# A change to a kernel

A Trainium2 kernel in Tile. Each change is traced through the code before it is run; then its result is given, and at the end why.

## The inputs

From the reference program:

~~~python
kernel_name = 'mk_metaformer_d1_conv_nchw256_00edd8'
~~~

The reference program's inputs, by name, type and shape:

~~~text
x: float32 [4, 256, 32, 32]
L0_conv_norm_w: float32 [256]
L0_conv_norm_b: float32 [256]
L0_conv_skip_scale: float32 [1]
L0_conv_m_inw: float32 [4, 256, 64]
L0_conv_m_convw: float32 [4, 128, 4]
L0_conv_m_convb: float32 [4, 128]
L0_conv_m_xpw: float32 [4, 36, 128]
L0_conv_m_dtw: float32 [4, 128, 4]
L0_conv_m_dtb: float32 [4, 128]
L0_conv_m_alog: float32 [4, 128, 16]
L0_conv_m_d: float32 [4, 128]
L0_conv_m_outw: float32 [4, 64, 128]
L0_conv_qdw_w: float32 [4, 64, 3]
L0_conv_qdw_b: float32 [4]
L0_conv_qpw_w: float32 [4, 4, 1]
L0_conv_qpw_b: float32 [4]
L0_conv_rdw_w: float32 [256, 1, 3]
L0_conv_rdw_b: float32 [256]
L0_conv_rpw_w: float32 [256, 256, 1]
L0_conv_rpw_b: float32 [256]
L0_conv_fdw_w: float32 [512, 1, 3]
L0_conv_fdw_b: float32 [512]
L0_conv_fpw_w: float32 [256, 512, 1]
L0_conv_fpw_b: float32 [256]
L0_conv_lc_w: float32 [256, 1, 3]
L0_conv_lc_b: float32 [256]
L0_conv_attn_inw: float32 [768, 256]
L0_conv_attn_inb: float32 [768]
L0_conv_attn_outw: float32 [256, 256]
L0_conv_attn_outb: float32 [256]
L0_conv_lgn_w: float32 [256]
L0_conv_lgn_b: float32 [256]
L0_conv_fc_w: float32 [256, 512]
L0_conv_fc_b: float32 [256]
L0_conv_dwc_w: float32 [256, 1, 3, 3]
L0_conv_dwc_b: float32 [256]
L0_conv_proj_w: float32 [256, 256]
L0_conv_proj_b: float32 [256]
L0_ffn_Wg: float32 [256, 8]
L0_ffn_bg: float32 [8]
L0_ffn_W1: float32 [8, 256, 1024]
L0_ffn_b1: float32 [8, 1024]
L0_ffn_W2: float32 [8, 1024, 256]
L0_ffn_b2: float32 [8, 256]
~~~

## The kernel

This version passes the check below. Parts that the changes do not touch are left out, as marked.

~~~python
from contextlib import ExitStack
import concourse.bass as bass
import concourse.tile as tile
from concourse import mybir
from concourse.bass import ds, ts
from concourse.masks import make_identity
from concourse._compat import with_exitstack
F32 = mybir.dt.float32
AF = mybir.ActivationFunctionType
ALU = mybir.AluOpType
AX = mybir.AxisListType
P = 128
C = 256
NC2 = C // P
HH = WW = 32
N = HH * WW
HALF = 512
NB, DM, DIN, DS, DTR, KC = 4, 64, 128, 16, 4, 4
NHEAD, HD = 8, 32
NE, DFF = 8, 1024
NHC = DFF // P
_VECS = [
# ... lines 23 to 28 left out
_AT = {}
# ... lines 30 to 33 left out
NCOL = _ncol
SPAN = 1e18
LOG_EXP = "natural_log_exp_and_others"
@with_exitstack
def kernel_body(ctx: ExitStack, tc: tile.TileContext, *args):
    nc = tc.nc
    B = args[0].shape[0]
    fpool = ctx.enter_context(tc.tile_pool(name="flag", bufs=1))
    sums = fpool.tile([P, 2, B * 4], F32, name="sums")
    bad = fpool.tile([1, 1], mybir.dt.int32, name="bad")
    network(tc, *args, sums=sums, bad=bad)
    again = nc.values_load(
        bad[0:1, 0:1], min_val=0, max_val=1, skip_runtime_bounds_check_because="0 or 1"
    )
    with tc.If(again > 0):
        network(tc, *args)
# ... lines 50 to 77 left out
):
    nc = tc.nc
    shifted = sums is None
    B = x.shape[0]
    cpool = ctx.enter_context(tc.tile_pool(name="consts", bufs=1))
    psum = ctx.enter_context(tc.tile_pool(name="psum", bufs=8, space=bass.MemoryType.PSUM))
    def ps_tile(name):
        return psum.tile([P, HALF], F32, tag="ps", name=name)
    dram = ctx.enter_context(tc.tile_pool(name="x1_dram", bufs=1, space=bass.MemoryType.DRAM))
    XD = [dram.tile([P, NC2, N], F32, name=f"XD_{b}") for b in range(B)]
    XL = [dram.tile([P, NC2, N], F32, name=f"XL_{b}") for b in range(B)]
    V = cpool.tile([P, NCOL], F32, name="V")
    nc.scalar.dma_start(V, vecs)
    def col(name, i=0, rows=slice(0, P)):
        at = _AT[name] + i
        return V[rows, at : at + 1]
    ident = cpool.tile([P, P], F32, name="ident")
    make_identity(nc, ident)
    ones_mean = cpool.tile([P, P], F32, name="ones_mean")
    nc.gpsimd.memset(ones_mean, 1.0 / C)
    eps6 = cpool.tile([P, 1], F32, name="eps6")
    nc.gpsimd.memset(eps6, 1e-6)
    eps5 = cpool.tile([P, 1], F32, name="eps5")
    nc.gpsimd.memset(eps5, 1e-5)
    eps11 = cpool.tile([P, 1], F32, name="eps11")
    nc.gpsimd.memset(eps11, 1e-11)
    one = cpool.tile([P, 1], F32, name="one")
    nc.gpsimd.memset(one, 1.0)
    experts = Experts(
        ctx, tc, psum, XD, V[:, _AT["b1"] : _AT["b1"] + NE * NHC], ident, eps5, ones_mean, Wg, bg,
        W1, W2, b2, out,
    )
    with tc.tile_pool(name="w_conv", bufs=1) as wp, tc.tile_pool(
        name="act8", bufs=8
    ) as act8, tc.tile_pool(name="act4", bufs=7) as act4, tc.tile_pool(
        name="act2", bufs=17
    ) as act2, tc.tile_pool(name="steps", bufs=2) as actd, tc.tile_pool(
        name="steps4", bufs=6
    ) as acts, tc.tile_pool(name="rows", bufs=3) as actc, tc.tile_pool(
        name="small", bufs=1
    ) as small, tc.tile_pool(
        name="spread", bufs=2, space=bass.MemoryType.DRAM
    ) as spread:
        def load(ap, name, eng):
            t = wp.tile(list(ap.shape), F32, name=name)
            eng.dma_start(t, ap)
            return t
# ... lines 125 to 131 left out
        wqkT_s = wp.tile([P, NC2, 4, P], F32, name="wqkT_s")
# ... lines 133 to 138 left out
        qk_b = wp.tile([P, 4], F32, name="qk_b")
# ... lines 140 to 148 left out
        vb = wp.tile([P, NC2], F32, name="vb")
        nc.scalar.dma_start(vb, vbias.rearrange("a (c p) -> p (a c)", p=P))
        ob = wp.tile([P, NC2], F32, name="ob")
# ... lines 152 to 161 left out
        prb = wp.tile([P, NC2], F32, name="prb")
        prp = ps_tile("prp")
        for co in range(NC2):
            for ci in range(NC2):
                nc.tensor.matmul(
                    prp[:, co : co + 1], projT_s[:, ci, ts(co, P)], col("norm_b", ci),
                    start=(ci == 0), stop=(ci == NC2 - 1),
                )
# ... lines 170 to 172 left out
        for ci in range(NC2):
            nc.vector.tensor_scalar(
                projT_s[:, ci, :], projT_s[:, ci, :], col("norm_w", ci), None, ALU.mult
            )
        fcm = wp.tile([P, 2 * NC2, 1], F32, name="fcm")
# ... lines 178 to 182 left out
        fcb = wp.tile([P, NC2], F32, name="fcb")
        fbp = ps_tile("fbp")
        for c in range(NC2):
            nc.tensor.matmul(
                fbp[:, 0:1], ones_mean, col("fc_b", c), start=(c == 0), stop=(c == NC2 - 1)
            )
        nc.vector.tensor_tensor(
# ... lines 190 to 193 left out
        GD, GS = DIN // 32, DS // 4
        states = [ts(i, 32) for i in range(4)]
        quads = wp.tile([P, 32], F32, name="quads")
        nc.vector.tensor_reduce(quads, ident.rearrange("p (s g) -> p g s", s=4), AX.X, ALU.add)
        A = wp.tile([P, GD, NB, GS], F32, name="A")
        inwk = wp.tile([P, NC2, KC, DIN], F32, name="inwk")
        wdt = wp.tile([P, NB, DIN], F32, name="wdt")
        al = act4.tile([P, GD, NB * DS], F32, tag="a4", name="al")
# ... lines 202 to 204 left out
        dtw_s = act4.tile([DTR, NB, DIN], F32, tag="a4", name="dtw_s")
        nc.scalar.dma_start(dtw_s, dtwT)
        def weights():
            for n in range(NB):
                r = slice((n % 2) * DM, (n % 2) * DM + DM)
                diag = a2(f"diag_{n}").rearrange("p (k d) -> p k d", k=KC)
                at = _AT["convw"] + n * KC
                nc.vector.tensor_tensor(
                    diag, ident.rearrange("p (a d) -> p a d", a=1).to_broadcast([P, KC, P]),
                    V[:, at : at + KC].rearrange("p (k a) -> p k a", a=1).to_broadcast([P, KC, P]),
                    ALU.mult,
                )
                taps = ps(f"taps_{n}")
                nc.tensor.matmul(
                    taps, ones, diag.rearrange("p k d -> p (k d)"), start=True, stop=True
                )
                yield 1
                nc.vector.tensor_tensor(
                    inwk[r, n // 2], taps[r].rearrange("p (k d) -> p k d", k=KC),
                    inwT_s[r, n // 2, 0:DIN].rearrange("p (a d) -> p a d", a=1)
                    .to_broadcast([DM, KC, DIN]),
                    ALU.mult,
                )
            for n in range(NB):
                xp = ps(f"xpw_{n}")
                nc.tensor.transpose(xp[0:DTR, 0:P], xpwT_s[:, n, 0:DTR], ident)
                xpw = a2(f"xpw_s_{n}", DTR)
                nc.scalar.copy(xpw[:, 0:P], xp[0:DTR, 0:P])
                yield 1
                wd = ps(f"wd_{n}")
                nc.tensor.matmul(wd[:, 0:P], xpw[:, 0:P], dtw_s[:, n, :], start=True, stop=True)
                nc.scalar.copy(wdt[:, n, :], wd[:, 0:P])
# ... lines 237 to 246 left out
        def ps(name):
            return psum.tile([P, HALF], F32, tag="ps", name=name)
        def a8(name):
            return act8.tile([P, NC2, N], F32, tag="a8", name=name)
        def a8_padded(name):
            t = act8.tile([P, NC2, N + 2], F32, tag="a8", name=name)
            nc.gpsimd.memset(t[:, :, 0:1], 0.0)
            nc.gpsimd.memset(t[:, :, N + 1 : N + 2], 0.0)
            return t
        def a4(name):
            return act4.tile([P, N], F32, tag="a4", name=name)
        def a2(name, rows=P):
            return act2.tile([rows, HALF], F32, tag="a2", name=name)
        def half(h):
            return ts(h, HALF)
        def log_exp():
            nc.scalar.preload_act_table_set(LOG_EXP)
        def root(r, var, eps, scale=1.0):
            nc.scalar.activation(r, var, AF.Ln, bias=eps, scale=scale)
            nc.scalar.activation(r, r, AF.Exp, scale=-0.5)
        def product(name, w, co, chunks):
            out = ps(name)
            for ci, chunk in enumerate(chunks):
                nc.tensor.matmul(
                    out, w[:, ci, ts(co, P)], chunk, start=(ci == 0), stop=(ci == len(chunks) - 1)
                )
            return out
        def column_mean(name, chunks):
            out = ps(name)
            for ci, chunk in enumerate(chunks):
                nc.tensor.matmul(
                    out, ones_mean, chunk, start=(ci == 0), stop=(ci == len(chunks) - 1)
                )
            return out
        def in_turn(items, make, use, lag=2):
            made = []
            for at in range(len(items) + lag):
                if at >= lag:
                    use(items[at - lag], made[at - lag])
                if at < len(items):
                    made.append(make(items[at]))
                yield 1
        CO_H = [(co, h) for co in range(NC2) for h in range(2)]
        def depthwise3(dst, c, src, c_src, w, wi, bias):
            nc.scalar.activation(
                dst[:, c, :], src[:, c_src, 0:N], AF.Identity, bias=bias, scale=col(w, 3 * wi)
            )
            yield 1
            for k in (1, 2):
                nc.vector.scalar_tensor_tensor(
                    dst[:, c, :], src[:, c_src, k : k + N], col(w, 3 * wi + k), dst[:, c, :],
                    ALU.mult, ALU.add,
                )
                yield 1
        def depthwise3_pe(name, dst, src, w, at, bias):
            diags = []
            def diagonals(c):
                for k in range(3):
                    diags.append(small.tile([P, P], F32, tag="diag", name=f"dg_{name}_{c}_{k}", bufs=4))
                    nc.scalar.activation(
                        diags[-1], ident, AF.Copy, scale=col(w, 3 * (at + c) + k)
                    )
            def taps(item):
                c, h = item
                out = ps(f"{name}_{c}_{h}")
                for k in range(3):
                    nc.tensor.matmul(
                        out, diags[3 * c + k], src[:, c, ds(k + h * HALF, HALF)],
                        start=(k == 0), stop=(k == 2),
                    )
                if item == (0, 1):
                    diagonals(1)
                return out
            diagonals(0)
            yield 1
            yield from in_turn(
                CO_H, taps,
                lambda item, out: nc.scalar.activation(
                    dst[:, item[0], half(item[1])], out, AF.Identity, bias=col(bias, at + item[0])
                ),
            )
        LEFT = KC - 1
        def edge(d):
            return slice(max(0, -d), HH - max(0, d)), slice(max(0, d), HH - max(0, -d))
        XN, XM = {}, {}
        def normalised(b):
            xn = XN[b] = act8.tile([P, NC2, N + LEFT], F32, tag="a8", name=f"xn_{b}")
            nc.gpsimd.memset(xn[:, :, 0:LEFT], 0.0)
            def part(c, h):
                return xn[:, c, ds(LEFT + h * HALF, HALF)]
            nc.sync.dma_start(xn[:, :, LEFT:], x[b].rearrange("(c p) n -> p c n", p=P))
            yield 4
            def centre(h, mean):
                for c in range(NC2):
                    nc.vector.tensor_tensor(part(c, h), part(c, h), mean, ALU.subtract)
# ... lines 342 to 346 left out
            for h in range(2):
# ... lines 348 to 354 left out
                yield 1
                root(r2[:, half(h)], var, eps11, scale=1.0 + 1e-5)
                yield 1
            for c in range(NC2):
# ... lines 359 to 364 left out
                nc.gpsimd.tensor_scalar(
                    xn[:, c, LEFT:], xn[:, c, LEFT:], col("norm_w", c), col("norm_b", c),
                    ALU.mult, ALU.add,
                )
                yield 1
        T = {}
        LEAD = 3
        NSTEP = GS * GD
        def where(n):
            return n // 2, slice((n % 2) * DM, (n % 2) * DM + DM)
        def project_u(b, n, h):
            c, rows = where(n)
            up = T[b, n, h, "up"] = ps(f"up_{b}_{n}_{h}")
            for k in range(KC):
                nc.tensor.matmul(
                    up, inwk[rows, c, k, :], XN[b][rows, c, ds(k + h * HALF, HALF)],
                    start=(k == 0), stop=(k == KC - 1),
                )
        def project_z(b, n, h):
            c, rows = where(n)
            zp = T[b, n, h, "zp"] = ps(f"zp_{b}_{n}_{h}")
            nc.tensor.matmul(
                zp, inwT_s[rows, c, ts(1, DIN)], XN[b][rows, c, ds(LEFT + h * HALF, HALF)],
                start=True, stop=True,
            )
        def copy_z(b, n, h):
            if h == 0:
                T[b, n, "z"] = a4(f"z_{b}_{n}")
            nc.scalar.copy(T[b, n, "z"][:, half(h)], T[b, n, h, "zp"])
        def silu(b, n):
            u = T[b, n, "u"] = a4(f"u_{b}_{n}")
            for h in range(2):
                nc.scalar.activation(
                    u[:, half(h)], T[b, n, h, "up"], AF.Silu, bias=col("convb", n)
                )
            for at in T.pop("z", []) + [(b, n, "z")]:
                nc.scalar.activation(T[at], T[at], AF.Silu)
            log_exp()
        def project_dt(b, n, h):
            dtp = T[b, n, h, "dtp"] = ps(f"dtp_{b}_{n}_{h}")
            nc.tensor.matmul(
                dtp, wdt[:, n, :], T[b, n, "u"][:, half(h)], start=True, stop=True
            )
        def softplus(b, n, h):
            dtp = T[b, n, h, "dtp"]
            low = T[b, n, h, "low"] = a2(f"low_{b}_{n}_{h}")
            over = T[b, n, h, "over"] = a2(f"over_{b}_{n}_{h}")
            nc.scalar.activation(low, dtp, AF.Abs, bias=col("dtb", n))
            nc.scalar.activation(over, dtp, AF.Relu, bias=col("dtb", n))
            nc.scalar.activation(low, low, AF.Exp, scale=-1.0)
            nc.scalar.activation(low, low, AF.Ln, bias=one)
        def sum_dt(b, n, h):
            both = T[b, n, h, "dt"] = actd.tile([P, 2, HALF], F32, tag="dt", name=f"dt_{b}_{n}_{h}")
            nc.gpsimd.tensor_tensor(both[:, 0, :], T[b, n, h, "low"], T[b, n, h, "over"], ALU.add)
        def times_u(b, n, h):
            both = T[b, n, h, "dt"]
            nc.gpsimd.tensor_tensor(
                both[:, 1, :], both[:, 0, :], T[b, n, "u"][:, half(h)], ALU.mult
            )
        def spread_dt(b, n, h, g):
            t = T[b, n, h, "dts", g] = acts.tile(
                [P, 2, HALF], F32, tag="dts", name=f"dts_{b}_{n}_{h}_{g}"
            )
            for r in states:
                nc.sync.dma_start(t[r], T[b, n, h, "dt"][ts(g, 32)])
        def project_c(b, n, h):
            cp = T[b, n, h, "cp"] = ps(f"cp_{b}_{n}_{h}")
            nc.tensor.matmul(
                cp[0:DS], xpwT_s[:, n, DTR + DS :], T[b, n, "u"][:, half(h)], start=True, stop=True
            )
        def copy_c(b, n, h):
            c_rows = a2(f"c_{b}_{n}_{h}", DS)
            nc.scalar.copy(c_rows, T[b, n, h, "cp"][0:DS])
            cd = T[b, n, h, "cd"] = spread.tile([DS, HALF], F32, tag="cd", name=f"cd_{b}_{n}_{h}")
            nc.sync.dma_start(cd, c_rows)
        def spread_c(b, n, h, q):
            t = T[b, n, h, "cs", q] = actc.tile([P, HALF], F32, tag="cs", name=f"cs_{b}_{n}_{h}_{q}")
            for i, r in enumerate(states):
                s = 4 * q + i
                nc.sync.dma_start(t[r], T[b, n, h, "cd"][s : s + 1, :].to_broadcast([32, HALF]))
        def spread_b(b, n, h, q):
            bs = T[b, n, h, "bs", q] = ps(f"bs_{b}_{n}_{h}_{q}")
            for i, r in enumerate(states):
                s = DTR + 4 * q + i
                nc.tensor.matmul(
                    bs[r], xpwT_s[:, n, s : s + 1].to_broadcast([P, 32]),
                    T[b, n, "u"][:, half(h)], start=True, stop=True,
                )
        def decay(b, n, h, i):
            q, g = divmod(i, GD)
            dA = T[b, n, h, "dA", i] = a2(f"dA_{b}_{n}_{h}_{i}")
            nc.scalar.activation(
                dA, T[b, n, h, "dts", g][:, 0, :], AF.Exp, scale=A[:, g, n, q : q + 1]
            )
        def step(b, n, h, i):
            q, g = divmod(i, GD)
            dBu = ps(f"dBu_{b}_{n}_{h}_{i}")
            nc.vector.tensor_tensor(
                dBu, T[b, n, h, "dts", g][:, 1, :], T[b, n, h, "bs", q], ALU.mult
            )
            hs = T[b, n, h, "hs", i] = a2(f"hs_{b}_{n}_{h}_{i}")
            if h == 0 and i == 0:
                T[b, n, "last"] = small.tile([P, NSTEP], F32, tag="last", name=f"last_{b}_{n}", bufs=2)
            last = T[b, n, "last"][:, i : i + 1]
            nc.vector.tensor_tensor_scan(
                hs, T[b, n, h, "dA", i], dBu, 0.0 if h == 0 else last, ALU.mult, ALU.add
            )
            if h == 0:
                nc.gpsimd.tensor_copy(last, hs[:, HALF - 1 : HALF])
            nc.gpsimd.tensor_tensor(hs, hs, T[b, n, h, "cs", q], ALU.mult)
        def sums_of(b, n, h, q):
            if q == 0:
                T[b, n, h, "yp"] = ps(f"yp_{b}_{n}_{h}")
            for g in range(GD):
                nc.tensor.matmul(
                    T[b, n, h, "yp"][ts(g, 32)], quads, T[b, n, h, "hs", q * GD + g],
                    start=(q == 0), stop=(q == GS - 1),
                )
        def gather(b, n, h):
            y = T[b, n, h, "y"] = a2(f"y_{b}_{n}_{h}")
            nc.vector.scalar_tensor_tensor(
                y, T[b, n, "u"][:, half(h)], col("dskip", n), T[b, n, h, "yp"], ALU.mult, ALU.add
            )
            nc.gpsimd.tensor_tensor(y, y, T[b, n, "z"][:, half(h)], ALU.mult)
        def project_out(b, n, h):
            _, rows = where(n)
            op = T[b, n, h, "op"] = ps(f"op_{b}_{n}_{h}")
            nc.tensor.matmul(op[rows], moutT_s[:, n, :], T[b, n, h, "y"], start=True, stop=True)
        def add_skip(b, n, h):
            c, rows = where(n)
            if n == 0 and h == 0:
                XM[b] = a8_padded(f"xm_{b}")
            nc.vector.scalar_tensor_tensor(
                XM[b][rows, c, ds(1 + h * HALF, HALF)], XN[b][rows, c, ds(LEFT + h * HALF, HALF)],
                col("skip", 0, rows), T[b, n, h, "op"][rows], ALU.mult, ALU.add,
            )
        before = {
# ... lines 502 to 516 left out
        def first_part():
# ... lines 518 to 520 left out
            for h in range(2):
                nc.scalar.activation(
                    u[:, half(h)], T[0, 0, h, "up"], AF.Silu, bias=col("convb", 0)
                )
            log_exp()
# ... lines 526 to 542 left out
        def scan(at, i, stop):
            b, n, h = parts[at]
            q, g = divmod(i, GD)
            if at > 0:
                for what, *args in before.get(i, ()):
                    if parts[at - 1] not in finished:
                        what(*parts[at - 1], *args)
            if at + 1 < len(parts):
                for what, *args in behind.get(i, ()):
                    if what is not spread_b or not stop:
                        what(*parts[at + 1], *args)
            nb, nn = (b, n + 1) if n + 1 < NB else (b + 1, 0)
            if nb < B:
                for what, *args in group[h].get(i, ()):
# ... lines 557 to 564 left out
            if ahead < NSTEP:
                decay(b, n, h, ahead)
            elif at + 1 < len(parts) and not stop:
                decay(*parts[at + 1], ahead - NSTEP)
            step(b, n, h, i)
        finished = set()
        def finish_part(at):
            part = parts[at]
            finished.add(part)
            sums_of(*part, GS - 1)
            yield 1
            gather(*part)
            yield 2
            project_out(*part)
            yield 1
            add_skip(*part)
            yield 1
        def resume(at):
            spread_b(*parts[at], 0)
            for i in range(LEAD):
                decay(*parts[at], i)
        XM2 = {}
        def convolutions(b):
# ... lines 588 to 596 left out
            for h in range(2):
                qd.append(ps(f"qd_{b}_{h}"))
                for i in range(6):
                    c, k = divmod(i, 3)
                    nc.tensor.matmul(
                        qd[h][0:NB], qdwT_s[:, c, k, :], xm[:, c, ds(k + h * HALF, HALF)],
# ... lines 603 to 606 left out
            for h in range(2):
                yield 1 - h
                qs.append(a2(f"qs_{b}_{h}", NB))
                nc.scalar.activation(
                    qs[h], qd[h][0:NB], AF.Identity, bias=col("qdw_b", 0, slice(0, NB))
                )
            yield 1
            def gate(c):
                gp = []
                for h in range(2):
                    gp.append(ps(f"gp_{b}_{c}_{h}"))
                    nc.tensor.matmul(
                        gp[h], qpwT_s[:, ts(c, P)], qs[h], start=True, stop=True
                    )
                return gp
            gs = []
            def sigmoid(c, gp):
                gs.append(a4(f"g_{b}_{c}"))
                for h in range(2):
                    nc.scalar.activation(
                        gs[c][:, half(h)], gp[h], AF.Sigmoid, bias=col("qpw_b", c)
                    )
                log_exp()
# ... lines 630 to 636 left out
            def residual(at, r):
                co, h = at
                inner = xm[:, co, ds(1 + h * HALF, HALF)]
                nc.vector.scalar_tensor_tensor(inner, r, col("rpw_b", co), inner, ALU.add, ALU.add)
            yield from in_turn(
                CO_H, lambda at: product(
# ... lines 643 to 648 left out
            def mixed(at, r):
                co, h = at
                inner = xl[:, co, ds(1 + h * HALF, HALF)]
                nc.vector.scalar_tensor_tensor(inner, r, col("fpw_b", co), inner, ALU.add, ALU.add)
            yield from in_turn(
                CO_H, lambda at: product(
# ... lines 655 to 659 left out
        def largest(b, g, q, k):
            each = small.tile([P, 4, N // P, 2], F32, tag="each", name=f"each_{b}_{g}")
            for i in range(4):
                r = ts(i, HD)
                for qt in range(N // P):
                    for h in range(2):
                        sp = ps(f"sp_{b}_{g}_{i}_{qt}_{h}")
                        nc.tensor.matmul(
                            sp, q[r, ts(qt, P)], k[r, half(h)], start=True, stop=True
                        )
                        nc.vector.tensor_reduce(
                            each[:, i, qt, h : h + 1], sp, AX.X, ALU.max, negate=True
                        )
            mneg = small.tile([P, 4 * N // P, 1], F32, tag="mneg", name=f"mneg_{b}_{g}")
            nc.vector.tensor_reduce(
                mneg, each.rearrange("p i t h -> p (i t) h"), AX.X, ALU.min
            )
            tp = ps(f"mT_{b}_{g}")
            nc.tensor.transpose(tp[0 : 4 * N // P, 0:P], mneg.rearrange("p i a -> p (i a)"), ident)
            mT = small.tile([4 * N // P, P], F32, tag="mT", name=f"mT_{b}_{g}")
            nc.scalar.copy(mT, tp[0 : 4 * N // P, 0:P])
# ... lines 681 to 687 left out
        OT, XLOC, QKV = {}, {}, {}
        NK = N // P
        def prepared(b):
            xm2 = XM2[b]
            v8 = a8(f"v8_{b}").rearrange("p c (t x) -> p (c t) x", x=C)
            def values(t2):
                vp = ps(f"vp_{b}_{t2}")
                for t in range(2):
                    for ci in range(NC2):
                        nc.tensor.matmul(
                            vp[:, ts(t, C)], xm2[:, ci, ds(1 + (2 * t2 + t) * P, P)],
                            wvT_s[:, ci, :], start=(ci == 0), stop=(ci == NC2 - 1),
                        )
                return vp
# ... lines 702 to 710 left out
            yield from in_turn(
# ... lines 712 to 716 left out
                lambda at, r: nc.scalar.activation(
                    qk[at[0]][:, at[1], half(at[2])], r, AF.Identity,
                    bias=qk_b[:, 2 * at[1] + at[0] : 2 * at[1] + at[0] + 1],
                ),
            )
        def attention(b):
            v8, qk = QKV.pop(b)
            rows = [
                largest(b, g, qk[g][:, 0, :], qk[g][:, 1, :]) if shifted else None
                for g in range(2)
            ]
            yield 1
            steps = [(g, h, kt) for g in range(2) for h in range(2) for kt in range(NK)]
            def logits(g, h, kt):
                q, k = qk[g][:, 0, :], qk[g][:, 1, :]
                sts = [ps(f"st_{b}_{g}_{h}_{kt}_{i}") for i in range(4)]
                for i in range(4):
                    r = ts(i, HD)
# ... lines 735 to 743 left out
                for i in range(4):
                    nc.scalar.activation(es[i], sts[i], AF.Exp, scale=1.0 / HD**0.5)
                return es
            ahead = logits(*steps[0])
            pairs, accs, ending = [], [None, None], []
            def sum_pair():
                kt, acc, es = pairs.pop()
                for i in range(4):
                    nc.tensor.matmul(
                        acc[ts(i, HD)], ones[:, 0:HD], es[i], start=(kt == 1), stop=(kt == NK - 1)
                    )
            def end_block(g, h, values, total):
# ... lines 756 to 764 left out
                if not shifted:
                    at = (2 * b + g) * 2 + h
                    nc.vector.tensor_reduce(sums[:, 0, at : at + 1], low, AX.X, ALU.min)
                    yield
                    nc.vector.tensor_reduce(sums[:, 1, at : at + 1], low, AX.X, ALU.max)
            for at, (g, h, kt) in enumerate(steps):
                es = ahead
                if at + 1 < len(steps):
                    ahead = logits(*steps[at + 1])
                if kt == 0:
                    accs = [ps(f"av_{b}_{g}_{h}_{w}") for w in range(2)]
                for i in range(4):
                    nc.tensor.matmul(
# ... lines 778 to 784 left out
                if kt % 2 == 0:
                    first = es
                else:
                    for i in range(4):
                        nc.vector.tensor_tensor(first[i], first[i], es[i], ALU.add)
# ... lines 790 to 792 left out
                if kt == NK - 1:
                    assert not ending
                    ending.append(end_block(g, h, *accs))
                if at == len(steps) - 3:
                    T["attended", b] = True
                yield 1
# ... lines 799 to 801 left out
        def local(b):
            yield 3
            XLOC[b] = a8(f"xloc_{b}")
            for c in range(NC2):
                yield from depthwise3(XLOC[b], c, XM2[b], c, "lc_w", c, col("lc_b", c))
            del XM2[b]
        def mixing(b):
            xloc, oT = XLOC.pop(b), OT.pop(b)
            xglo = a8(f"xglo_{b}")
            yield from in_turn(
# ... lines 812 to 815 left out
                lambda at, r: nc.scalar.activation(
                    xglo[:, at[0], half(at[1])], r, AF.Identity, bias=ob[:, at[0] : at[0] + 1]
                ),
            )
            xc = a8(f"xc_{b}")
            both = (xloc, xglo)
            yield from in_turn(
# ... lines 823 to 826 left out
                lambda at, r: nc.scalar.activation(
                    xc[:, at[0], half(at[1])], r, AF.Identity, bias=fcb[:, at[0] : at[0] + 1]
                ),
            )
            def inverse_deviation(name):
                r = a4(f"r_{name}")
                def squares(h):
                    sq = [a2(f"sq_{name}_{h}_{c}") for c in range(NC2)]
                    for c in range(NC2):
                        nc.scalar.activation(sq[c], xc[:, c, half(h)], AF.Square)
                    return sq
                for h in range(2):
                    sq = squares(h)
                    yield 1
                    var = column_mean(f"var_{name}_{h}", sq)
                    yield 2
                    root(r[:, half(h)], var, eps5)
                    yield 1
                yield 1
                for c in range(NC2):
                    nc.vector.tensor_tensor(xc[:, c, :], xc[:, c, :], r, ALU.mult)
                    yield 1
            yield from inverse_deviation(f"lgn_{b}")
            for c in range(NC2):
                nc.scalar.activation(
                    xc[:, c, :], xc[:, c, :], AF.Gelu, bias=col("lgn_b", c), scale=col("lgn_w", c)
                )
            log_exp()
            yield 2
            mv = small.tile([P, NC2, 2], F32, tag="mv", name=f"mv_{b}")
            for c in range(NC2):
                st = small.tile([P, 2, 6], F32, tag="bn", name=f"bn_{b}_{c}", bufs=2)
                for h in range(2):
                    nc.vector.bn_stats(st[:, h, :], xc[:, c, half(h)])
                nc.vector.bn_aggr(mv[:, c, :], st.rearrange("p a b -> p (a b)"))
                yield 1
            rs = small.tile([P, NC2, 2], F32, tag="rs", name=f"rs_{b}")
            root(rs[:, :, 0:1], mv[:, :, 1:2], eps5)
            yield 1
            nc.vector.scalar_tensor_tensor(
                rs[:, :, 1:2], mv[:, :, 0:1], -1.0, rs[:, :, 0:1], ALU.mult, ALU.mult
            )
            yield 1
            xi = a8(f"xi_{b}")
            xz = []
            for c in range(NC2):
                xz.append(
                    act4.tile([P, HH, WW], F32, tag="a4", name=f"xz_{b}_{c}")
                )
                nc.scalar.activation(
                    xz[c].rearrange("p i j -> p (i j)"), xc[:, c, :], AF.Identity,
                    bias=rs[:, c, 1:2], scale=rs[:, c, 0:1],
                )
                nc.scalar.activation(
                    xi[:, c, :], xz[c].rearrange("p i j -> p (i j)"), AF.Identity,
                    bias=col("dwc_b", c), scale=col("dwc_w", 9 * c + 4),
                )
                yield 1
                for k in (0, 1, 2, 3, 5, 6, 7, 8):
                    acc = xi[:, c, :].rearrange("p (i j) -> p i j", j=WW)
                    (to_i, at_i), (to_j, at_j) = (edge(d - 1) for d in divmod(k, 3))
                    nc.vector.scalar_tensor_tensor(
                        acc[:, to_i, to_j], xz[c][:, at_i, at_j], col("dwc_w", 9 * c + k),
                        acc[:, to_i, to_j], ALU.mult, ALU.add,
                    )
                    yield 1 if k % 2 else 0
            xc = xi
            def centre(h, mean):
                for c in range(NC2):
                    nc.vector.tensor_tensor(
                        xc[:, c, half(h)], xc[:, c, half(h)], mean, ALU.subtract
                    )
            xr = a8(f"xr_{b}")
            nc.sync.dma_start(xr, x[b].rearrange("(c p) n -> p c n", p=P))
            yield from in_turn(
                range(2),
                lambda h: column_mean(f"mean_{b}_{h}", [xc[:, c, half(h)] for c in range(NC2)]),
                centre,
            )
            yield from inverse_deviation(f"fin_{b}")
            def residual(at, r):
                co, h = at
                inner = xr[:, co, half(h)]
                nc.vector.scalar_tensor_tensor(
                    inner, r, prb[:, co : co + 1], inner, ALU.add, ALU.add
                )
            yield from in_turn(
                CO_H, lambda at: product(
                    f"pr_{b}_{at[0]}_{at[1]}", projT_s, at[0],
                    [xc[:, ci, half(at[1])] for ci in range(NC2)],
                ), residual,
            )
            nc.sync.dma_start(XD[b], xr)
            yield from experts.dispatch(
                b, xr, act8.tile(experts.XR, F32, tag="a8", name=f"XR_{b}"), root
            )
        ALL = {
            mybir.EngineType.PE, mybir.EngineType.DVE, mybir.EngineType.Activation,
            mybir.EngineType.Pool, mybir.EngineType.SP,
        }
        running = []
        tick = 0
        def start(*what):
            running.extend([tick, w] for w in what)
        def beat():
            nonlocal tick
            tick += 1
            for one_ in list(running):
                while one_[0] <= tick:
                    try:
                        one_[0] += max(next(one_[1]), 0)
                    except StopIteration:
                        running.remove(one_)
                        break
        def drain():
            while running:
                beat()
        def one_by_one(*what):
            for w in what:
                yield from w
        def whole(b):
            T["whole", b] = True
        PARTS = 2 * NB
        with tc.manual_schedule(engines=ALL):
# ... lines 951 to 954 left out
            for b in range(B):
                for p in range(PARTS):
                    at = b * PARTS + p
                    stop = b > 0 and p == PARTS // 2 - 1 or at == len(parts) - 1
                    if b == 0 and p == 2:
                        start(normalised(1))
# ... lines 961 to 967 left out
                    if b > 0 and p == PARTS // 2 - 1:
# ... lines 969 to 977 left out
                        resume(at + 1)
            start(finish_part(len(parts) - 1))
            drain()
            whole(B - 1)
# ... lines 982 to 987 left out
    if not shifted:
        with tc.tile_pool(name="judge", bufs=1) as jp:
            most = jp.tile([P, 1], F32, name="most")
            nc.vector.tensor_reduce(most, sums[:, 1, :], AX.X, ALU.max)
            nc.vector.tensor_scalar(most, most, SPAN, None, ALU.is_ge)
            least = jp.tile([P, 1], F32, name="least")
            nc.vector.tensor_reduce(least, sums[:, 0, :], AX.X, ALU.min)
            nc.vector.tensor_scalar(least, least, 1.0 / SPAN, None, ALU.is_le)
            nc.vector.tensor_tensor(most, most, least, ALU.max)
            any_ = ps_tile("any")
            nc.tensor.matmul(any_[0:1, 0:1], ones_mean[:, 0:1], most, start=True, stop=True)
            nc.vector.tensor_scalar(bad, any_[0:1, 0:1], 0.0, None, ALU.is_gt)
    experts.run()
def queue_behind(tc, ins, other):
    tc.add_manual_dep(
        ins.ins, other.ins.name,
        mybir.DependencyInfo(mybir.DependencyClass.NoSync, mybir.DependencyReason.DATA),
        reason="order of one queue",
    )
class Experts:
    T = 256
    NT = N // P
    ROW = C + 4
    XR = [P, NT, ROW]
    def __init__(self, ctx, tc, psum, XD, b1, ident, eps5, ones_mean, Wg, bg, W1, W2, b2, out):
        nc = self.nc = tc.nc
        self.tc, self.psum, self.XD, self.b1, self.ident, self.eps5 = tc, psum, XD, b1, ident, eps5
        self.W1, self.W2, self.b2, self.out = W1, W2, b2, out
        B = self.B = len(XD)
        T, NT = self.T, self.NT
        NTOK = self.NTOK = B * N
        self.NTILE = NTOK * 2 // T + NE - 1
        PITCH = self.PITCH = NTOK + T
        self.SPARE = NE * PITCH
        md = ctx.enter_context(
            tc.tile_pool(name="moe_dram", bufs=1, space=bass.MemoryType.DRAM)
        )
        self.XS = md.tile([self.SPARE + T, self.ROW], F32, name="XS")
        self.Y = md.tile([2 * NTOK + P, C], F32, name="Y")
        m0 = self.m0 = ctx.enter_context(tc.tile_pool(name="moe0", bufs=1))
        blank = self.blank = m0.tile([P, self.ROW], F32, name="blank")
# ... lines 1029 to 1034 left out
        Wg_s = m0.tile([P, NC2, NE], F32, name="Wg_s")
        nc.gpsimd.dma_start(Wg_s, Wg)
        bg_s = self.bg_s = m0.tile([P, NE], F32, name="bg_s")
        nc.gpsimd.dma_start(bg_s, bg.partition_broadcast(P))
        gm = psum.tile([P, HALF], F32, tag="ps", name="gm")
# ... lines 1040 to 1043 left out
        Wg_c = self.Wg_c = m0.tile([P, NC2, NE], F32, name="Wg_c")
        for c in range(NC2):
            nc.vector.tensor_tensor(Wg_c[:, c, :], Wg_s[:, c, :], gm[:, 0:NE], ALU.subtract)
        def numbers(name, pattern, base, multiplier=0):
            t = m0.tile([P, NT, NE], F32, name=name)
            nc.gpsimd.iota(
                t, pattern, base=base, channel_multiplier=multiplier,
                allow_small_or_imprecise_dtypes=True,
            )
            return t
        self.num = numbers("num", [[0, NT], [1, NE]], -NE)
        self.region = numbers("region", [[0, NT], [PITCH, NE]], 0)
        self.every = m0.tile([P, P], F32, name="every")
        nc.gpsimd.memset(self.every, 1.0)
        self.before = m0.tile([P, P], F32, name="before")
# ... lines 1059 to 1062 left out
        self.follows = m0.tile([P, NE, NT], F32, name="follows")
        nc.gpsimd.memset(self.follows, 1.0)
        nc.gpsimd.memset(self.follows[:, :, 0:1], 0.0)
        self.count = m0.tile([P, NE, B + 1], F32, name="count")
# ... lines 1067 to 1069 left out
    def blank_rows(self, at):
        ins = self.nc.scalar.dma_start(
            self.XS[ds(at, self.T), :].rearrange("(n p) c -> p n c", p=P),
            self.blank.rearrange("p (a c) -> p a c", a=1)
            .to_broadcast([P, self.T // P, self.ROW]),
        )
        for other in self.sent:
            self.tc.declare_no_dep(ins.ins, other.ins, reason="no two share a row")
        self.sent.append(ins)
    def blank_ends(self):
        nc, B = self.nc, self.B
        ends = self.m0.tile([P, NE, 1], mybir.dt.int32, name="ends_i")
# ... lines 1082 to 1093 left out
    def first_largest(self, logits, tagname, other=None):
        nc, NT = self.nc, self.NT
        m = self.s1(f"m{tagname}")
        nc.vector.tensor_reduce(m, logits, AX.X, ALU.max)
        eq = self.s3(f"eq{tagname}")
        nc.vector.tensor_tensor(eq, logits, self.all_e(m), ALU.is_equal)
        nc.vector.tensor_tensor(eq, eq, self.num, ALU.mult)
        at = self.s1(f"at{tagname}")
        nc.vector.tensor_reduce(at, eq, AX.X, ALU.min)
        if other is None:
            nc.vector.tensor_scalar(at, at, -1.0, None, ALU.min)
        else:
            last = self.s1("last")
            nc.vector.tensor_scalar(last, other, -1.0, -1.0, ALU.is_ge, ALU.mult)
            nc.vector.scalar_tensor_tensor(at, last, -1.0, at, ALU.add, ALU.min)
        nc.vector.tensor_tensor(eq, self.num, self.all_e(at), ALU.is_equal)
        return m, eq, at
    def all_e(self, a):
        return a.to_broadcast([P, self.NT, NE])
    def s3(self, name):
        return self.m0.tile([P, self.NT, NE], F32, tag=name, name=name)
    def s1(self, name):
        return self.m0.tile([P, self.NT, 1], F32, tag=name, name=name)
    def dispatch(self, b, X1, XR, root):
        nc, tc, psum, m0, NT = self.nc, self.tc, self.psum, self.m0, self.NT
        s1, s3, all_e = self.s1, self.s3, self.all_e
        def bank(name):
            return psum.tile([P, HALF], F32, tag="ps", name=name)
        mv = m0.tile([P, NT, 2], F32, tag="mv", name=f"mv_{b}")
        for t2 in range(NT // 2):
            raw = bank(f"raw_{b}_{t2}")
            for t in range(2):
                for c in range(NC2):
                    nc.tensor.transpose(
                        raw[:, ds(t * C + c * P, P)], X1[:, c, ts(2 * t2 + t, P)], self.ident
                    )
            yield 1
# ... lines 1131 to 1134 left out
            for t in (2 * t2, 2 * t2 + 1):
                st = m0.tile([P, 6], F32, tag="st", name=f"st_{b}_{t}", bufs=3)
# ... lines 1137 to 1170 left out
        W = NT * NE
# ... lines 1172 to 1191 left out
        tot = m0.tile([P, NE, NT], F32, tag="tot", name=f"tot_{b}")
        nc.vector.tensor_copy(tot, cp[:, W : 2 * W].rearrange("p (t e) -> p e t", e=NE))
        upto = m0.tile([P, NE, NT], F32, tag="upto", name=f"upto_{b}")
# ... lines 1195 to 1199 left out
        acc = m0.tile([P, NE, NT], F32, tag="acc", name=f"acc_{b}")
        nc.vector.tensor_tensor_scan(
            acc.rearrange("p e t -> p (e t)"), self.follows.rearrange("p e t -> p (e t)"),
            upto.rearrange("p e t -> p (e t)"), 0.0, ALU.mult, ALU.add,
        )
        yield 1
        nc.vector.tensor_copy(count[:, :, b + 1 : b + 2], acc[:, :, NT - 1 : NT])
        nc.vector.tensor_tensor(acc, acc, tot, ALU.subtract)
        place = s3("place")
        nc.vector.tensor_tensor(
            place, cp[:, 0:W].rearrange("p (t e) -> p t e", e=NE),
            acc.rearrange("p e t -> p t e"), ALU.add,
        )
        nc.vector.tensor_tensor(place, place, self.region, ALU.add)
        to = m0.tile([P, 2, NT], mybir.dt.int32, tag="to", name=f"to_{b}", bufs=2)
# ... lines 1215 to 1222 left out
        apart = m0.tile([P, 1], F32, tag="apart", name=f"apart_{b}")
# ... lines 1224 to 1235 left out
    def follow(self, ins, others, reason):
        kind = mybir.DependencyInfo(
            mybir.DependencyClass.Sync, mybir.DependencyReason.DATA
        )
        for other in others:
            self.tc.add_manual_dep(ins.ins, other.ins.name, kind, reason=reason)
    def tables(self, m1):
        nc, B, T, NTILE, NTOK = self.nc, self.B, self.T, self.NTILE, self.NTOK
        total = self.count[:, :, B : B + 1]
        K = NTOK // T
        steps = m1.tile([P, NE, K], F32, name="steps")
# ... lines 1247 to 1251 left out
        ntile = m1.tile([P, 1, NE], F32, name="ntile")
        nc.vector.tensor_reduce(ntile.rearrange("p a e -> p e a"), steps, AX.X, ALU.add)
        ends = m1.tile([P, 1, NE], F32, name="ends")
# ... lines 1255 to 1257 left out
        starts = m1.tile([P, 1, NE], F32, name="starts")
        nc.vector.tensor_tensor(starts, ends, ntile, ALU.subtract)
        S = [P, NTILE, NE]
        which = m1.tile(S, F32, name="which")
# ... lines 1262 to 1265 left out
        past = m1.tile(S, F32, name="past")
        nc.vector.tensor_tensor(past, which, ends.to_broadcast(S), ALU.is_ge)
        inside = self.inside = m1.tile(S, F32, name="inside")
        nc.vector.tensor_tensor(inside, which, starts.to_broadcast(S), ALU.is_ge)
        nc.vector.tensor_tensor(inside, inside, past, ALU.subtract)
        expert = self.expert = m1.tile([P, NTILE, 1], F32, name="expert")
        nc.vector.tensor_reduce(expert, past, AX.X, ALU.add)
        nc.vector.tensor_scalar(expert, expert, float(NE - 1), None, ALU.min)
        nc.vector.tensor_tensor(which, which, starts.to_broadcast(S), ALU.subtract)
        nc.vector.tensor_scalar(
# ... lines 1276 to 1279 left out
        first = m1.tile([P, NTILE, 1], F32, name="first")
        nc.vector.tensor_reduce(first, which, AX.X, ALU.add)
        table = self.table = m1.tile([P, 2, NTILE], mybir.dt.int32, name="table")
# ... lines 1283 to 1286 left out
    def run(self):
        tc = self.tc
        with tc.tile_pool(name="moe1", bufs=1) as m1, tc.tile_pool(
            name="moe2", bufs=2
        ) as m2, tc.tile_pool(name="w_moe", bufs=3) as wm:
            self.tables(m1)
            for j in range(self.NTILE):
                self.one_tile(j, m2, wm)
            for b in range(self.B):
                self.bring_back(b, m2)
    def one_tile(self, j, m2, wm):
        nc, tc, psum, T, ROW = self.nc, self.tc, self.psum, self.T, self.ROW
# ... lines 1299 to 1307 left out
        w1 = wm.tile([P, NC2, DFF], F32, tag="w1", name=f"w1_{j}")
        nc.sync.dma_start(w1, self.W1[ds(e, 1)].rearrange("a (c p) f -> p (a c) f", p=P))
        xs = m2.tile([P, 2, ROW], F32, tag="xs", name=f"xs_{j}", bufs=3)
        ins = nc.sync.dma_start(xs, self.XS[ds(row, T), :].rearrange("(t p) c -> p t c", p=P))
        if j == 0:
            self.follow(ins, self.sent, "all rows are in")
            self.loaded = ins
        else:
            queue_behind(tc, ins, self.loaded)
        w2 = wm.tile([P, NHC, C], F32, tag="w2", name=f"w2_{j}")
        nc.sync.dma_start(w2, self.W2[ds(e, 1)].rearrange("a (k p) c -> p (a k) c", p=P))
        b2_s = wm.tile([P, C], F32, tag="b2", name=f"b2_{j}")
        nc.sync.dma_start(b2_s, self.b2[ds(e, 1), :].partition_broadcast(P))
        mine = m2.tile([P, NHC, NE], F32, tag="mine", name=f"mine_{j}")
# ... lines 1322 to 1325 left out
        b1_s = m2.tile([P, NHC, 1], F32, tag="b1", name=f"b1_{j}")
        nc.vector.tensor_reduce(b1_s, mine, AX.X, ALU.add)
        xp = psum.tile([P, HALF], F32, tag="ps", name=f"xp_{j}")
        for t in range(2):
            for c in range(NC2):
                nc.tensor.transpose(xp[:, ds(c * T + t * P, P)], xs[:, t, ts(c, P)], self.ident)
        xT = m2.tile([P, NC2, T], F32, tag="xT", name=f"xT_{j}")
        nc.vector.tensor_copy(xT.rearrange("p c t -> p (c t)"), xp[:, 0 : NC2 * T])
        late = m2.tile([P, 2, 1], F32, tag="late", name=f"late_{j}")
# ... lines 1335 to 1337 left out
        wgt = m2.tile([P, 2, 1], F32, tag="wgt", name=f"wgt_{j}", bufs=4)
        nc.vector.tensor_tensor(wgt, late, xs[:, :, C + 2 : C + 3], ALU.mult)
        nc.vector.tensor_tensor(wgt, wgt, xs[:, :, C + 1 : C + 2], ALU.add)
        dest = m2.tile([P, 2, 1], mybir.dt.int32, tag="dest", name=f"dest_{j}", bufs=4)
# ... lines 1342 to 1344 left out
        hs = m2.tile([P, NHC, T], F32, tag="hs", name=f"hs_{j}")
        for k2 in range(NHC // 2):
            hp = psum.tile([P, 2, T], F32, tag="ps", name=f"h_{j}_{k2}")
            for i in range(2):
                k = 2 * k2 + i
                for c in range(NC2):
# ... lines 1351 to 1353 left out
                    )
                nc.scalar.activation(hs[:, k, :], hp[:, i, :], AF.Gelu, bias=b1_s[:, k, :])
        yp = psum.tile([P, HALF], F32, tag="ps", name=f"y_{j}")
        for t in range(2):
# ... lines 1358 to 1362 left out
        ys = m2.tile([P, 2, C], F32, tag="ys", name=f"ys_{j}", bufs=4)
# ... lines 1364 to 1374 left out
    def bring_back(self, b, m2):
        nc, NT, NTOK = self.nc, self.NT, self.NTOK
        X1 = m2.tile([P, NC2, N], F32, tag="X1", name=f"X1_{b}")
        nc.scalar.dma_start(X1, self.XD[b])
        yy = []
        for j in range(2):
            y = m2.tile([P, NT, C], F32, tag=f"yy{j}", name=f"yy_{b}_{j}", bufs=1)
# ... lines 1382 to 1386 left out
        for c in range(NC2):
            for h in range(2):
                op = self.psum.tile([P, HALF], F32, tag="ps", name=f"o_{b}_{c}_{h}")
                for t in range(NT // 2):
                    nc.tensor.transpose(
                        op[:, ts(t, P)], yy[0][:, h * (NT // 2) + t, ts(c, P)], self.ident
                    )
                part = X1[:, c, ts(h, HALF)]
                nc.vector.tensor_tensor(part, part, op, ALU.add)
        nc.sync.dma_start(self.out[b].rearrange("(c p) n -> p c n", p=P), X1)
def _layout(inp):
    import numpy as np
    g = {k.replace("L0_conv_", "").replace("L0_ffn_", "ffn_"): np.asarray(v) for k, v in inp.items()}
    def T(w):
        return w.T.reshape(-1, P, w.shape[0]).transpose(1, 0, 2)
    def vec(v):
        return v.reshape(-1, P).T
    def taps(w):
        t = w.reshape(w.shape[0] // P, P, -1)
        return t.transpose(1, 0, 2).reshape(P, -1)
# ... lines 1407 to 1409 left out
    qk_b = np.zeros((P, 8), np.float32)
    for i, (w, bias) in enumerate(((qw, qb), (kw, kb))):
        wt = T(w)
        for h in range(NHEAD):
            at, cols = 64 * (h % 2), slice(h * HD, (h + 1) * HD)
            wqkT[:, :, 4 * i + h // 2, at : at + HD] = wt[:, :, cols]
            qk_b[at : at + HD, 4 * i + h // 2] = bias[cols]
    inwT = np.zeros((P, 2, 2 * DIN), np.float32)
    qdwT = np.zeros((P, 2, 3, NB), np.float32)
# ... lines 1419 to 1424 left out
    cols = {k: vec(g[k]) for k in (
        "norm_w", "norm_b", "lgn_w", "lgn_b", "fc_b", "dwc_b", "proj_b", "rdw_b", "rpw_b",
        "fdw_b", "fpw_b", "lc_b", "attn_outb")}
    cols.update(
# ... lines 1429 to 1431 left out
        alog=g["m_alog"].transpose(1, 0, 2).reshape(P, -1),
        rdw_w=taps(g["rdw_w"]), fdw_w=taps(g["fdw_w"]), lc_w=taps(g["lc_w"]),
        dwc_w=taps(g["dwc_w"]), b1=g["ffn_b1"].reshape(NE * NHC, P).T,
    )
    x = g["x"]
# ... lines 1437 to 1459 left out
def kernel(**inputs):
# ... lines 1461 to 1466 left out
    for name, a in _layout(inputs).items():
        a = _np.ascontiguousarray(a)
        arrays[f"in_{name}_dram"] = a
        args.append(
            nc.dram_tensor(
# ... lines 1472 to 1475 left out
    args.append(nc.dram_tensor("out_0_dram", (shape[0], C, N), F32, kind="ExternalOutput").ap())
# ... lines 1477 to 1481 left out
~~~

## The check

Each version is built for the chip and then run in the instruction-level simulator with its race detector on. The run must end, and the outputs must be finite and agree with the reference within bounds. A version can fail by a data race, a semaphore race, a deadlock, NaN or inf, wrong values, a read of memory that it has not written, or a refusal by the build. The simulator fills memory that was never written with NaN and refuses most reads of bytes that still belong to an earlier tile. Tile gives a tile its slot at its first write; tiles of one tag take their slots in the order in which the code first writes them, while other ready work may be reordered; a deadlock over slots is found when the kernel is built.

## Change 1, to the kernel above

~~~diff
--- before.py
+++ after.py
@@ -869,6 +869,34 @@
             yield 1
             xi = a8(f"xi_{b}")
             xz = []
+            order = [
+                [(c, k) for k in ks]
+                for c in range(NC2) for ks in ((4, 0), (1, 2), (3, 5), (6, 7), (8,))
+            ]
+            diags, banks = {}, {}
+            def diagonals(at):
+                for c, k in order[at] if at < len(order) else ():
+                    diags[c, k] = small.tile(
+                        [P, P], F32, tag="diag", name=f"dg_{b}_{c}_{k}", bufs=4
+                    )
+                    nc.scalar.activation(
+                        diags[c, k], ident, AF.Copy, scale=col("dwc_w", 9 * c + k)
+                    )
+            def taps(at):
+                for c, k in order[at]:
+                    if k == 4:
+                        banks[c] = [ps(f"dw_{b}_{c}_{h}") for h in range(2)]
+                    (to_i, at_i), (to_j, at_j) = (edge(d - 1) for d in divmod(k, 3))
+                    move = at_i.start - to_i.start
+                    for h in range(2):
+                        lo, hi = max(to_i.start, h * HH // 2), min(to_i.stop, (h + 1) * HH // 2)
+                        nc.tensor.matmul(
+                            banks[c][h].rearrange("p (i j) -> p i j", j=WW)[
+                                :, lo - h * HH // 2 : hi - h * HH // 2, to_j
+                            ],
+                            diags[c, k], xz[c][:, lo + move : hi + move, at_j],
+                            start=(k == 4), stop=(k == 8),
+                        )
             for c in range(NC2):
                 xz.append(
                     act4.tile([P, HH, WW], F32, tag="a4", name=f"xz_{b}_{c}")
@@ -877,19 +905,19 @@
                     xz[c].rearrange("p i j -> p (i j)"), xc[:, c, :], AF.Identity,
                     bias=rs[:, c, 1:2], scale=rs[:, c, 0:1],
                 )
-                nc.scalar.activation(
-                    xi[:, c, :], xz[c].rearrange("p i j -> p (i j)"), AF.Identity,
-                    bias=col("dwc_b", c), scale=col("dwc_w", 9 * c + 4),
-                )
-                yield 1
-                for k in (0, 1, 2, 3, 5, 6, 7, 8):
-                    acc = xi[:, c, :].rearrange("p (i j) -> p i j", j=WW)
-                    (to_i, at_i), (to_j, at_j) = (edge(d - 1) for d in divmod(k, 3))
-                    nc.vector.scalar_tensor_tensor(
-                        acc[:, to_i, to_j], xz[c][:, at_i, at_j], col("dwc_w", 9 * c + k),
-                        acc[:, to_i, to_j], ALU.mult, ALU.add,
-                    )
-                    yield 1 if k % 2 else 0
+                diagonals(c)
+                yield 1
+            for at in range(len(order)):
+                taps(at)
+                diagonals(at + 2)
+                yield 1
+                if at % 5 == 4:
+                    c = at // 5
+                    for h in range(2):
+                        nc.scalar.activation(
+                            xi[:, c, half(h)], banks[c][h], AF.Identity, bias=col("dwc_b", c)
+                        )
+            yield 1
             xc = xi
             def centre(h, mean):
                 for c in range(NC2):
~~~

### Trace

1. The diff, hunk by hunk.
 - Hunk 1, `order`: ten groups of (c, k) pairs, five per channel chunk c.
 - Hunk 1, `diagonals(at)`: allocates [P, P] fp32 tiles from `small`, tag "diag", `bufs=4`. ScalarE writes them from `ident` and `col("dwc_w", 9 * c + k)`.
 - Hunk 1, `taps(at)`: allocates two PSUM tiles per c (tag "ps") when k is 4. It issues matmuls from `xz[c]` through the diagonals into sub-rectangles of the banks.
 - Hunk 2: removes the ScalarE centre tap and the eight VectorE taps into `xi`. It adds `diagonals(c)` in the c loop, a ten-trip tap loop, ScalarE copies of the banks with bias into `xi`, and new yields.

2. Order of taps. For c=0, `((4, 0), (1, 2), (3, 5), (6, 7), (8,))` gives indices 0 to 4; for c=1, indices 5 to 9. Each of the nine k occurs once per c, 4 first and 8 last. At index 4, `at % 5 == 4` gives c = 0; at index 9, c = 1. Both match the bank filled last.

3. Geometry. `edge(-1)` gives to = 1:32 and from = 0:31; `edge(0)` gives 0:32 twice; `edge(1)` gives to = 0:31 and from = 1:32. So `move` is -1, 0 or 1.
 - k=0, h=0: lo=1, hi=16, bank rows 1:16, source rows 0:15, 15 rows each. Columns are 1:32 from 0:31.
 - k=0, h=1: lo=16, hi=32, bank rows 0:16, source rows 15:31.
 - k=4: full 16 by 32 for both halves, 512 outputs.
 - k=8, h=0: lo=0, hi=16, source rows 1:17. h=1: lo=16, hi=31, bank rows 0:15, source 17:32.
 Source and output shapes agree, nothing leaves `xz`, and the border handling equals that of the removed taps. The largest output, 512 fp32, fills exactly one bank.

4. Accumulation. `start=(k == 4)` is the first write to each bank and covers all 512 columns on all 128 partitions. The Trainium skill's PSUM page says such a matmul clears the has_written bits of the whole bank and then overwrites; later matmuls without the flag add where the bit is set. All 512 bits are set by k=4, so the 31-wide and 15-row rectangles add. Could another group's start clear them midway? `banks[c]` are two tiles, and `ps` hands out [P, HALF] fp32, a full bank each, so no other group shares one. The stop flag at k=8 covers only part of the bank; the same page says last_mm has no observable effect. Values: a diagonal of w times `xz` gives w·x per partition with exact zeros elsewhere; fp32 sums differ from the VectorE ones only in rounding.

5. Operands. The stationary operand `diags[c, k]` is [128, 128] and symmetric, so its transpose does not matter. The moving operand is a 3-D pattern in SBUF with partitions in dim 0. The ScalarE copy reads PSUM [P, 512] and writes `xi[:, c, half(h)]`, also 512, with a [P, 1] bias; this is legal. `AF.Copy` and `AF.Identity` are the filler functions that the skill places in every table set, so the set prepared by `log_exp()` is not lost.

6. "diag" slots. `diagonals(0)` and `diagonals(1)` in the c loop write 4 tiles: (0,4), (0,0), (0,1), (0,2). After `taps(0)`, `diagonals(2)` wants two slots, those of group 0, whose last readers are matmuls already queued on PE. Middle trip at=3: groups 4 (one tile) and 5 (two) are live, three in all. At at=8 and 9, `order[at] if at < len(order) else ()` yields nothing. At most four are live. The write waits on PE, and PE's `taps(0)` reads only earlier ScalarE work, so there is no cycle inside `mixing` over these slots.

7. Can another user of "diag" interleave? `depthwise3_pe` uses the same tag and count, holding three at a time. If it ran between, its ScalarE writes would wait on `taps(1)`, while its own matmuls could stand ahead of `taps(1)` on PE: a cycle. So does a convolution run beside this stage of `mixing`? `depthwise3_pe` appears to serve `convolutions`, whose calls fall in omitted lines, as do the `start` calls. The printed driver shows `start(finish_part(len(parts) - 1))`, `drain()`, `whole(B - 1)`: `beat` repeats until `running` is empty before the last batch is declared whole. If the last batch's convolution is started only after that `drain()`, any earlier batch's `mixing` already running has ended. An earlier batch's own convolution precedes its `mixing`, through `XM2`. The printed lines therefore give no overlap, although the exact starts are not visible.

8. "a4" slots. Before, `xz_0` had its last read before `xz_1` was first written. Now both are written in the c loop and read to index 4 and 9, so `mixing` holds two. `r_lgn` was last read before the Gelu, and `r_fin` is first written after the taps. Beside it the scan holds u and z of the current n, u and z of the next, and briefly the previous pair until `gather`. The previous pair goes at the start of a part and the next u comes with `silu` later, so about five plus two meets `bufs=7`. The gate of `convolutions` already builds `gs` of two such tiles, so two beside the scan is not a new level. This closes only as far as the omitted `before` and `group` tables allow.

9. PSUM slots. `banks[0]` is held from trip 0 to the copy after trip 4's yield; `banks[1]` is first written at trip 5, after that copy is queued. So two are held at a time. Does a long hold block eight slots? `yp` is held from `q == 0` to `q == GS - 1` while each `step` takes a fresh `dBu`, so slots come from whatever is free and not in strict rotation. The `in_turn` products of `mixing` with lag 2 also keep two outstanding. The peak contributed by `mixing` is still two, though now at other ticks of the scan.

10. Removed block. VectorE's in-place chain on `xi` goes with its waits. `xi` is now written only by ScalarE, all four (c, h) pieces, before `column_mean` reads it and `centre` subtracts. Tile tracks these reads and writes. Nobody else read `xi` early, and `xc = xi` still follows.

11. Names and closures. `taps`, `diagonals`, `diags` and `order` are local to `mixing`; the `taps` of `weights` and `depthwise3_pe` are separate scopes. In `diagonals`, c and k are its own loop variables. `xz[c]` exists for both c before `taps(0)`. SBUF grows by nothing: the "diag" tag already had four [P, P] slots.

12. Weighing. Geometry, accumulation and ordering close. The remaining exposure is slot pressure in "a4", "ps" and "diag" under the fixed schedule, which would show as a deadlock at build. The riskiest new access is the ScalarE write of the group 2 diagonals into the slots of group 0, closed by `taps(at)` preceding `diagonals(at + 2)`. The forecast is a pass, with a slot deadlock the next likeliest result.

Verdict before the run: it passes the check (chance of passing: 75 in 100).

### Result

The version passed the check. It also gave the right result on a Trainium2 chip.

## Why change 1 passed

A near version deadlocked:

~~~text
DeadlockException: Deadlock detected!
Tile dts_1_3_1_2_5147 (needed by I-5148, InstDMACopy from kernel.py::429) is waiting for a slot of tag 'dts' of pool 'steps4' (bufs=6); all of that tag's slots are held by dts_1_3_0_0_4772, dts_1_3_0_1_4788, dts_1_3_0_2_4814, dts_1_3_0_3_4834, dts_1_3_1_0_5076, dts_1_3_1_1_5106.
Tile up_2_0_1_5081 (needed by I-5082, InstMatmult from kernel.py::379) is waiting for a slot of tag 'ps' of pool 'psum' (bufs=8); all of that tag's slots are held by bs_1_3_0_2_4961, bs_1_3_0_3_5053, dw_0_0_0_4974, dw_0_0_1_4975, dw_0_1_0_5068, dw_0_1_1_5069, up_2_0_0_5048, yp_1_3_0_4988.
[cut]
~~~

From that version to this one:

~~~diff
--- before.py
+++ after.py
@@ -870,8 +870,11 @@
             xi = a8(f"xi_{b}")
             xz = []
-            order = [(c, k) for c in range(NC2) for k in (4, 0, 1, 2, 3, 5, 6, 7, 8)]
+            order = [
+                [(c, k) for k in ks]
+                for c in range(NC2) for ks in ((4, 0), (1, 2), (3, 5), (6, 7), (8,))
+            ]
             diags, banks = {}, {}
             def diagonals(at):
-                for c, k in order[at : at + 2]:
+                for c, k in order[at] if at < len(order) else ():
                     diags[c, k] = small.tile(
                         [P, P], F32, tag="diag", name=f"dg_{b}_{c}_{k}", bufs=4
@@ -881,5 +884,5 @@
                     )
             def taps(at):
-                for c, k in order[at : at + 2]:
+                for c, k in order[at]:
                     if k == 4:
                         banks[c] = [ps(f"dw_{b}_{c}_{h}") for h in range(2)]
@@ -903,18 +906,17 @@
                     bias=rs[:, c, 1:2], scale=rs[:, c, 0:1],
                 )
-                diagonals(2 * c)
-                yield 1
-            for at in range(0, len(order) + 2, 2):
-                if at < len(order):
-                    taps(at)
-                    diagonals(at + 4)
-                    yield 1
-                for c in range(NC2):
-                    if at == (10, len(order))[c]:
-                        for h in range(2):
-                            nc.scalar.activation(
-                                xi[:, c, half(h)], banks[c][h], AF.Identity, bias=col("dwc_b", c)
-                            )
-                        yield 1
+                diagonals(c)
+                yield 1
+            for at in range(len(order)):
+                taps(at)
+                diagonals(at + 2)
+                yield 1
+                if at % 5 == 4:
+                    c = at // 5
+                    for h in range(2):
+                        nc.scalar.activation(
+                            xi[:, c, half(h)], banks[c][h], AF.Identity, bias=col("dwc_b", c)
+                        )
+            yield 1
             xc = xi
             def centre(h, mean):
~~~

The change could most easily have broken on the eight slots of tag `ps`, which the interleaved scan also uses (`bs`, `yp`, `dBu`, `up`).

In this version the groups never cross a channel chunk: c=0 is indices 0 to 4, c=1 is 5 to 9. After trip 4, `if at % 5 == 4` queues the two ScalarE copies out of `banks[0]`. `taps(5)` first writes `banks[1]` after that, so no more than two `dw` banks are ever claimed whose copy out is not yet queued.

The near version used one flat list of 18 and slices `order[at : at + 2]`. At `at` = 8 the slice is (0, 8) and (1, 4), so `banks[1]` was claimed while `banks[0]` was still full. The copy for c=0 came only at `at` = 10, after `taps(10)`, `diagonals(14)` and a yield.

The message shows it: `dw_0_0_0`, `dw_0_0_1`, `dw_0_1_0` and `dw_0_1_1` hold four slots, and two `bs`, one `up` and `yp_1_3_0` the rest. `up_2_0_1` then finds none. The other half of the cycle is likely the scan work and copies queued behind it; the cut message does not name it.

The deciding rule, a fixed number of slots per tag with a deadlock found at build, comes from the message and the check's text.

The trace in hindsight. The forecast was right. Step 9 decided it: `banks[1]` is first written at trip 5, after the copy of `banks[0]` is queued. Its "two are held at a time" holds in the order of the code only: PE may take free slots for `banks[1]` before ScalarE has run that copy, but the copy then no longer stands behind later work of `mixing`.

Step 9 has one false phrase: "`yp` is held from `q == 0` to `q == GS - 1`". `gather` reads `yp` after `sums_of(*part, GS - 1)` and a `yield 1`, so the slot is held until `gather`.

Step 7 rested on left-out starts: its `drain` argument covers only the last batch. Step 8's "about five plus two" was an estimate over omitted tables. The pass settles that neither "a4", "ps" nor "diag" deadlocks in this schedule, and the chip run gave the right result.

To carry over. When taps move from an in-place accumulation into PSUM banks beside other interleaved work, check at which trip each bank pair is first written and when the previous pair's copy out is queued. A grouping that straddles two outputs doubles the banks held at once.
